# A change to a kernel

A Trainium2 kernel in raw Bass. Each change is traced through the code before it is run; then its result is given, and at the end why.

## The inputs

The reference program's inputs, by name, type and shape:

~~~text
x: float32 [16, 128, 128]
fside_BxSxS_0: float32 [16, 128, 128]
itok_B_0_5: int32 [16]
itok_B_0_2: int32 [16]
itok_B_0_7: int32 [16]
L0_cond_braak_embed: float32 [6, 128]
L0_attn_Wq: float32 [128, 128]
L0_attn_Wk: float32 [128, 128]
L0_attn_Wv: float32 [128, 128]
L0_attn_Wo: float32 [128, 128]
L0_cond2_Wi0: float32 [5, 128, 512]
L0_cond2_Wi1: float32 [5, 128, 512]
L0_cond2_Wo: float32 [5, 512, 128]
L0_cond2_sWi0: float32 [128, 512]
L0_cond2_sWi1: float32 [128, 512]
L0_cond2_sWo: float32 [512, 128]
L0_cond2_g0: float32 [256, 128]
L0_cond2_g1: float32 [128, 2]
L0_ffn_Wg: float32 [128, 8]
L0_ffn_bg: float32 [8]
L0_ffn_We: float32 [8, 128, 128]
L0_ffn_be: float32 [8, 128]
L1_cond_W1: float32 [128, 32]
L1_cond_b1: float32 [32]
L1_cond_v: float32 [32]
L1_attn_Wq: float32 [128, 128]
L1_attn_Wk: float32 [128, 128]
L1_attn_Wv: float32 [128, 256]
L1_attn_Wg: float32 [128, 256]
L1_attn_Wo: float32 [256, 128]
L1_attn_gn_weight: float32 [64]
L1_cond2_weight: float32 [8, 128, 128]
L1_cond2_bias: float32 [8, 128]
L1_ffn_w1: float32 [512, 128]
L1_ffn_b1: float32 [512]
L1_ffn_w2: float32 [128, 512]
L1_ffn_b2: float32 [128]
~~~

## The kernel

This version passes the check below. Parts that the changes do not touch are left out, as marked.

~~~python
from contextlib import ExitStack
import concourse.bass as bass
from concourse import mybir
F32 = mybir.dt.float32
BF16 = mybir.dt.bfloat16
F16 = mybir.dt.float16
FP8 = mybir.dt.float8e4
I32 = mybir.dt.int32
ALU = mybir.AluOpType
ACT = mybir.ActivationFunctionType
AX = mybir.AxisListType.X
P = 128
B = 16
NEG = -1.0e30
H0, DH0 = 16, 8
HQ = 4
QUARTERS = H0 // HQ
E0, FF = 5, 512
FC = FF // P
NE = 8
A1 = 32
H1, DV1 = 4, 64
VD = H1 * DV1
def ge(eng, sem, count):
    if isinstance(count, int) and count <= 0:
        return
    eng.wait_ge(sem, count)
def apart(eng, passed):
    eng.sem_inc(passed, 1)
def row(t):
    return slice(t, t + 1) if isinstance(t, int) else bass.ds(t, 1)
def steps(eng, lag, step):
    head = (lag + 3) // 2 * 2
    for t in range(head):
        step(t, t % 2, t // 2)
    with eng.Fori(head // 2, B // 2) as k:
        step(2 * k, 0, k)
        step(2 * k + 1, 1, k)
    for t in range(B, B + lag):
        step(t, t % 2, t // 2)
def live(t, lag):
    return not isinstance(t, int) or 0 <= t - lag < B
def layer0_attention(nc, D, on, after):
    sb, sem, bank, xx, ident, idx = on.sb, on.sem, on.bank, on.xx, on.ident, on.idx
    eb = sb("eb", [P, B, P])
    kt = sb("kt", [P, B, P])
    vs = sb("vs", [P, 2, P])
    wqk = sb("wqk", [P, 4, P])
    wv = sb("wv", [P, P])
    wo = sb("wo", [P, P])
    rope0 = sb("rope0", [P, 4, P])
    own = sb("own", [P, HQ])
    identb = sb("identb", [P, P], BF16)
    causal = sb("causal", [P, HQ, P], BF16)
    causalf = sb("causalf", [P, P])
    a_bf = sem("a_bf")
    qts = sb("qts", [P, 2, P])
    nmc = sb("nmc", [P, 2])
    pc = sb("pc", [P, 2, P])
    sumc = sb("sumc", [P, 2])
    rc = sb("rc", [P, 2])
    pn = sb("pn", [P, 2, P])
    pts = sb("pts", [P, 2, P])
    yts = sb("yts", [P, 2, P])
    rtmp = sb("rtmp", [P, 4, P])
    qkr = sb("qkr", [P, 2, 2, P])
    kbd = sb("kbd", [P, 2, HQ, P])
    va = sb("va", [P, 2, H0, DH0 + 1])
    nmh = sb("nmh", [P, 2, HQ])
    ph = sb("ph", [P, 2, HQ, P])
    pth = sb("pth", [P, 2, HQ, P])
    rh = sb("rh", [P, H0])
    ao = sb("ao", [P, P])
    aot = sb("aot", [P, P])
    s_idx, s_ident, s_x, s_xt = sem("s_idx"), sem("s_ident"), sem("s_x"), sem("s_xt")
    s_eb, s_kt, s_wqk, s_wvo, s_rope0, s_small0 = (sem(n) for n in (
        "s_eb", "s_kt", "s_wqk", "s_wvo", "s_rope0", "s_small0"))
    (a_ones, a_qt, a_s, a_max, a_exp, a_rec, a_pn, a_ptp, a_pt, a_ytp, a_yt, a_qk, a_vp, a_v, a_rt, a_rope, a_kbd,
     a_hs, a_hm, a_he, a_ht, a_hev_d, a_hev_a, a_pv, a_rh, a_ao, a_atp, a_aot, a_ow, a_x) = (sem(n) for n in (
         "a_ones", "a_qt", "a_s", "a_max", "a_exp", "a_rec", "a_pn", "a_ptp", "a_pt", "a_ytp", "a_yt", "a_qk", "a_vp",
         "a_v", "a_rt", "a_rope", "a_kbd", "a_hs", "a_hm", "a_he", "a_ht", "a_hev_d", "a_hev_a", "a_pv", "a_rh", "a_ao",
         "a_atp", "a_aot", "a_ow", "a_x"))
    s_vs = [sem("s_vs0"), sem("s_vs1")]
    block = nc.Block()
    with block:
        @block.sync
        def _(sp):
            sp.dma_start(idx[:, :, :], D["idx"]).then_inc(s_idx, 16)
            sp.dma_start(xx[:, 1], D["xt"]).then_inc(s_xt, 16)
            sp.dma_start(kt[:, :, :], D["kt"]).then_inc(s_kt, 16)
            sp.wait_ge(s_idx, 16)
            with sp.Fori(0, B) as b:
                stage = sp.value_load(idx[0:1, 0, bass.ds(b, 1)], min_val=0, max_val=5)
                sp.dma_start(eb[:, bass.ds(b, 1), :].rearrange("p o s -> p (o s)"),
                             D["braak"][bass.ds(stage, 1), :].to_broadcast([P, P])).then_inc(s_eb, 16)
            sp.dma_start(ident[:, :], D["ident"]).then_inc(s_ident, 16)
            sp.dma_start(wqk[:, :, :], D["wqk"]).then_inc(s_wqk, 16)
            sp.dma_start(wv[:, :], D["wv"]).then_inc(s_wvo, 16)
            sp.dma_start(wo[:, :], D["wo"]).then_inc(s_wvo, 16)
            sp.dma_start(rope0[:, :, :], D["rope0"]).then_inc(s_rope0, 16)
            sp.dma_start(own[:, :], D["own"]).then_inc(s_small0, 16)
            sp.dma_start(causalf[:, :], D["causal"]).then_inc(s_small0, 16)
            sp.dma_start(xx[:, 0], D["x"]).then_inc(s_x, 16)
            def step(t, p, k):
                ge(sp, a_ytp, t - 1)
                sp.dma_start(vs[:, p, :], D["v"][row(t)].rearrange("o t d -> (o t) d")).then_inc(s_vs[p], 16)
            steps(sp, 0, step)
            after(sp)
        @block.gpsimd
        def _(pool):
            pool.memset(va[:, :, :, DH0:DH0 + 1], 1.0).then_inc(a_ones, 1)
            pool.wait_ge(s_small0, 32)
            def step(t, p, k):
                ge(pool, a_rope, t + 1)
                ge(pool, a_hs, 4 * (t - 1))
                apart(pool, on.passed_pool)
                for j in range(HQ):
                    ins = pool.tensor_scalar(kbd[:, p, j, :], qkr[:, p, 1, :], own[:, j:j + 1], 1.0, ALU.mult, ALU.mult)
                ins.then_inc(a_kbd, 1)
            steps(pool, 0, step)
        @block.tensor
        def _(pe):
            pe.wait_ge(s_kt, 16)
            pe.wait_ge(s_ident, 16)
            pe.wait_ge(s_wqk, 16)
            pe.wait_ge(s_wvo, 32)
            pe.wait_ge(a_bf, 2)
            pe.wait_ge(a_ones, 1)
            def scores(h, ph_, g):
                n = 4 * h + g
                b = bank[3 + g % 2]
                ge(pe, a_he, n - 1)
                if g == 0:
                    ge(pe, a_kbd, h + 1)
                pe.matmul(b, qkr[32 * g:32 * g + 32, ph_, 0, :], kbd[32 * g:32 * g + 32, ph_, :, :],
                          start=True, stop=False)
                pe.matmul(b, identb[:, :], causal[:, :, :], start=False, stop=True).then_inc(a_hs, 1)
            def turn(h, g):
                n = 4 * h + g
                b = bank[5 + g % 2]
                ge(pe, a_he, n + 1)
                ge(pe, a_hev_d if g % 2 == 0 else a_hev_a, 2 * h + g // 2)
                for j in range(HQ):
                    ins = pe.transpose(b[:, j * P:(j + 1) * P], ph[:, g % 2, j, :], ident[:, :])
                ins.then_inc(a_ht, 1)
            def weigh(h, ph_, g):
                ge(pe, a_hev_d if g % 2 == 0 else a_hev_a, 2 * h + g // 2 + 1)
                if g == 0:
                    ge(pe, a_v, h + 1)
                    ge(pe, a_x, h)
                for j in range(HQ):
                    k = HQ * g + j
                    ins = pe.matmul(bank[7][:, k * 9:k * 9 + 9], pth[:, g % 2, j, :], va[:, ph_, k, :],
                                    start=True, stop=True)
                ins.then_inc(a_pv, 1)
            def step(t, p, k):
                c, h, o = t, t - 1, t - 2
                q = 1 - p
                if live(t, 1):
                    scores(h, q, 0)
                if live(t, 0):
                    ge(pe, a_qt, c + 1)
                    ge(pe, a_yt, c)
                    pe.matmul(bank[0][:, 0:P], qts[:, p, :], kt[:, row(c), :], start=True, stop=True).then_inc(a_s, 1)
                if live(t, 1):
                    scores(h, q, 1)
                if live(t, 2):
                    ge(pe, a_ao, o + 1)
                    pe.transpose(bank[7][:, 0:P], ao[:, :], ident[:, :]).then_inc(a_atp, 1)
                if live(t, 1):
                    turn(h, 0)
                if live(t, 2):
                    ge(pe, a_aot, o + 1)
                    pe.matmul(bank[7][:, 0:P], aot[:, :], wo[:, :], start=True, stop=True)
                    pe.matmul(bank[7][:, P:2 * P], wo[:, :], aot[:, :], start=True, stop=True).then_inc(a_ow, 1)
                if live(t, 0):
                    ge(pe, a_pn, c + 1)
                    pe.transpose(bank[0][:, 0:P], pn[:, p, :], ident[:, :]).then_inc(a_ptp, 1)
                if live(t, 1):
                    scores(h, q, 2)
                if live(t, 0):
                    ge(pe, a_pt, c + 1)
                    ge(pe, s_vs[p], 16 * (k + 1))
                    pe.matmul(bank[0][:, 0:P], vs[:, p, :], pts[:, p, :], start=True, stop=True).then_inc(a_ytp, 1)
                if live(t, 1):
                    turn(h, 1)
                    weigh(h, q, 0)
                    scores(h, q, 3)
                if live(t, 0):
                    ge(pe, a_yt, c + 1)
                    ge(pe, a_rt, c)
                    for j in range(4):
                        ins = pe.matmul(bank[2][:, j * P:(j + 1) * P], wqk[:, j, :], yts[:, p, :], start=True, stop=True)
                    ins.then_inc(a_qk, 1)
                    ge(pe, a_v, c)
                    pe.matmul(bank[1][:, 0:P], yts[:, p, :], wv[:, :], start=True, stop=True).then_inc(a_vp, 1)
                if live(t, 1):
                    turn(h, 2)
                    weigh(h, q, 1)
                    turn(h, 3)
                    weigh(h, q, 2)
                    weigh(h, q, 3)
            steps(pe, 2, step)
        @block.scalar
        def _(act):
            def exps(h, g):
                ge(act, a_hm, 4 * h + g + 1)
                ge(act, a_ht, 4 * h + g - 1)
                for j in range(HQ):
                    ins = act.activation(ph[:, g % 2, j, :], bank[3 + g % 2][:, j * P:(j + 1) * P], ACT.Exp,
                                         bias=nmh[:, g % 2, j:j + 1])
                ins.then_inc(a_he, 1)
            def turned(h, g):
                ge(act, a_ht, 4 * h + g + 1)
                ge(act, a_pv, 4 * h + g - 1)
                act.activation(pth[:, g % 2, :, :], bank[5 + g % 2], ACT.Copy).then_inc(a_hev_a, 1)
            act.preload_act_table(ACT.Exp)
            def step(t, p, k):
                c, h, o = t, t - 1, t - 2
                if live(t, 1):
                    exps(h, 0)
                if live(t, 0):
                    ge(act, a_max, c + 1)
                    ge(act, a_pn, c - 1)
                    act.activation(pc[:, p, :], bank[0][:, 0:P], ACT.Exp, bias=nmc[:, p:p + 1],
                                   accum_out=sumc[:, p:p + 1]).then_inc(a_exp, 1)
                if live(t, 2):
                    ge(act, a_atp, o + 1)
                    ge(act, a_ow, o)
                    act.activation(aot[:, :], bank[7][:, 0:P], ACT.Copy).then_inc(a_aot, 1)
                if live(t, 1):
                    exps(h, 1)
                if live(t, 0):
                    ge(act, a_ptp, c + 1)
                    ge(act, a_ytp, c - 1)
                    act.activation(pts[:, p, :], bank[0][:, 0:P], ACT.Copy).then_inc(a_pt, 1)
                if live(t, 1):
                    exps(h, 2)
                if live(t, 0):
                    ge(act, a_ytp, c + 1)
                    ge(act, a_vp, c - 1)
                    act.activation(yts[:, p, :], bank[0][:, 0:P], ACT.Copy).then_inc(a_yt, 1)
                if live(t, 1):
                    turned(h, 1)
                    exps(h, 3)
                if live(t, 0):
                    ge(act, a_vp, c + 1)
                    ge(act, a_pv, 4 * (c - 1))
                    act.activation(va[:, p, :, 0:DH0], bank[1][:, 0:P].rearrange("p (h d) -> p h d", h=H0),
                                   ACT.Copy).then_inc(a_v, 1)
                if live(t, 1):
                    turned(h, 3)
            steps(act, 2, step)
        @block.vector
        def _(dve):
            dve.wait_ge(s_ident, 16)
            dve.tensor_copy(identb[:, :], ident[:, :]).then_inc(a_bf, 1)
            dve.wait_ge(s_small0, 32)
            dve.tensor_copy(causal[:, :, :], causalf[:, :].unsqueeze(1).to_broadcast([P, HQ, P])).then_inc(a_bf, 1)
            dve.wait_ge(s_xt, 16)
            dve.wait_ge(s_eb, 16 * B)
            dve.wait_ge(s_rope0, 16)
            dve.wait_ge(s_x, 16)
            def maxima(h, g):
                ge(dve, a_hs, 4 * h + g + 1)
                ge(dve, a_he, 4 * h + g - 1)
                dve.tensor_reduce(nmh[:, g % 2, :], bank[3 + g % 2].rearrange("p (h k) -> p h k", h=HQ), AX, ALU.max,
                                  negate=True).then_inc(a_hm, 1)
            def turned(h, g):
                ge(dve, a_ht, 4 * h + g + 1)
                ge(dve, a_pv, 4 * h + g - 1)
                dve.tensor_copy(pth[:, g % 2, :, :], bank[5 + g % 2]).then_inc(a_hev_d, 1)
            def step(t, p, k):
                c, h, o = t, t - 1, t - 2
                if live(t, 0):
                    ge(dve, a_s, c - 1)
                    dve.tensor_tensor(qts[:, p, :], xx[:, 1, row(c), :], eb[:, row(c), :], ALU.add).then_inc(a_qt, 1)
                if live(t, 1):
                    maxima(h, 0)
                if live(t, 2):
                    ge(dve, a_pv, 4 * (o + 1))
                    ge(dve, a_atp, o)
                    av = bank[7][:, 0:H0 * 9].rearrange("p (h e) -> p h e", h=H0)
                    dve.reciprocal(rh[:, :], av[:, :, DH0:DH0 + 1]).then_inc(a_rh, 1)
                    ge(dve, a_rh, o + 1)
                    dve.tensor_tensor(ao[:, :].rearrange("p (h d) -> p h d", h=H0), av[:, :, 0:DH0],
                                      rh[:, :].unsqueeze(2).to_broadcast([P, H0, DH0]), ALU.mult).then_inc(a_ao, 1)
                if live(t, 0):
                    ge(dve, a_s, c + 1)
                    ge(dve, a_exp, c - 1)
                    dve.tensor_reduce(nmc[:, p:p + 1], bank[0][:, 0:P], AX, ALU.max, negate=True).then_inc(a_max, 1)
                if live(t, 1):
                    maxima(h, 1)
                if live(t, 0):
                    ge(dve, a_exp, c + 1)
                    dve.reciprocal(rc[:, p:p + 1], sumc[:, p:p + 1]).then_inc(a_rec, 1)
                    ge(dve, a_rec, c + 1)
                    ge(dve, a_ptp, c - 1)
                    dve.tensor_scalar(pn[:, p, :], pc[:, p, :], rc[:, p:p + 1], None, ALU.mult).then_inc(a_pn, 1)
                if live(t, 1):
                    turned(h, 0)
                if live(t, 2):
                    ge(dve, a_ow, o + 1)
                    both = xx[:, :, row(o), :]
                    dve.tensor_tensor(both, bank[7][:, 0:2 * P].rearrange("p (a n) -> p a n", a=2), both,
                                      ALU.add).then_inc(a_x, 1)
                if live(t, 1):
                    maxima(h, 2)
                    maxima(h, 3)
                if live(t, 0):
                    ge(dve, a_qk, c + 1)
                    ge(dve, a_rope, c)
                    dve.tensor_tensor(rtmp[:, :, :], bank[2].rearrange("p (j s) -> p j s", j=4), rope0[:, :, :],
                                      ALU.mult).then_inc(a_rt, 1)
                    ge(dve, a_rt, c + 1)
                    ge(dve, a_hs, 4 * (c - 1))
                    ge(dve, a_kbd, c - 1)
                    dve.tensor_tensor(qkr[:, p, :, :], rtmp[:, 0:4:2, :], rtmp[:, 1:4:2, :], ALU.add).then_inc(a_rope, 1)
                if live(t, 1):
                    turned(h, 2)
            steps(dve, 2, step)
def layer0_gated_ffn(nc, D, on):
    sb, sem, bank, xx, idx, load = on.sb, on.sem, on.bank, on.xx, on.idx, on.load
    ewi = sb("ewi", [P, 2, 2, FF])
# ... lines 325 to 344 left out
    with nc.Block() as block:
        @block.sync
        def _(sp):
            def step(t, p, k):
                ge(sp, b_dn[0], t - 1)
                e = sp.value_load(idx[0:1, 1, row(t)], min_val=0, max_val=E0 - 1)
                sp.dma_start(ewi[:, p, 0, :], D["ewi0"][bass.ds(e, 1)].rearrange("o d f -> (o d) f")).then_inc(s_ew[p], 16)
                sp.dma_start(ewi[:, p, 1, :], D["ewi1"][bass.ds(e, 1)].rearrange("o d f -> (o d) f")).then_inc(s_ew[p], 16)
                sp.dma_start(ewo[:, p, :, :], D["ewo"][bass.ds(e, 1)].rearrange("o p c d -> (o p) c d")).then_inc(s_ew[p], 16)
            steps(sp, 0, step)
        @block.tensor
        def _(pe):
# ... lines 357 to 370 left out
            def step(t, p, k):
                if live(t, 0):
                    up(t, 1, load["swi"])
                if live(t, 1):
                    ge(pe, b_est, t - 2)
                    down(t - 1, 1 - p, 0, ewo[:, 1 - p])
                if live(t, 0):
                    ge(pe, s_ew[p], 48 * (k + 1))
                    up(t, 0, ewi[:, p])
                if live(t, 1):
                    down(t - 1, 1 - p, 1, load["swo"])
            steps(pe, 1, step)
            pe.wait_ge(b_est, B)
            pe.matmul(bank[6][:, 0:B], load["g0"][:, 0, :], est[:, 0, :, 0], start=True, stop=False)
            pe.matmul(bank[6][:, 0:B], load["g0"][:, 1, :], est[:, 1, :, 0], start=False, stop=True).then_inc(b_g, 1)
            pe.wait_ge(b_relu, 1)
            pe.matmul(bank[7][:, 0:B], load["g1"][:, 0, :], hgate[:, :], start=True, stop=True)
            pe.matmul(bank[7][:, B:2 * B], load["g1"][:, 1, :], hgate[:, :], start=True, stop=True).then_inc(b_l, 1)
        @block.scalar
        def _(act):
            act.preload_act_table(ACT.Gelu_apprx_tanh)
            def step(t, p, k):
                for w, lag in ((1, 0), (0, 0)):
                    if live(t, lag):
                        ge(act, b_up[w], t + 1)
                        ge(act, b_hid[w], t)
                        act.activation(gel[:, w, :], bank[2 * w], ACT.Gelu_apprx_tanh).then_inc(b_gel[w], 1)
                    if w == 1 and live(t, 2):
                        o = t - 2
                        ge(act, b_dn[0], o + 1)
                        ge(act, b_dn[1], o + 1)
                        act.activation(est[:, :, row(o), :], bank[4 + p][:, 0:2 * P].rearrange("p (w s) -> p w s", w=2),
                                       ACT.Copy).then_inc(b_est, 1)
            steps(act, 2, step)
            act.preload_act_table(ACT.Exp)
            act.wait_ge(b_d, 1)
            act.activation(eg[:, :, :], dg[:, :, :], ACT.Exp).then_inc(b_e, 1)
            act.wait_ge(b_w, 1)
            for b in range(B):
                act.activation(est1[:, b, :], est[:, 1, b, :], ACT.Copy, scale=wg[:, 1, b:b + 1]).then_inc(b_sh, 1)
        @block.vector
        def _(dve):
            def step(t, p, k):
                for w in (1, 0):
                    ge(dve, b_gel[w], t + 1)
                    ge(dve, b_dn[w], t - 1)
                    dve.tensor_tensor(hid[:, p, w, :], gel[:, w, :], bank[2 * w + 1], ALU.mult).then_inc(b_hid[w], 1)
            steps(dve, 0, step)
            dve.wait_ge(b_g, 1)
            dve.tensor_scalar(hgate[:, :], bank[6][:, 0:B], 0.0, None, ALU.max).then_inc(b_relu, 1)
            dve.wait_ge(b_l, 1)
            dve.tensor_copy(lg[:, :, :], bank[7][:, 0:2 * B].rearrange("p (w b) -> p w b", w=2)).then_inc(b_lc, 1)
            dve.wait_ge(b_lc, 1)
            dve.tensor_tensor(mg[:, :], lg[:, 0, :], lg[:, 1, :], ALU.max).then_inc(b_m, 1)
            dve.wait_ge(b_m, 1)
            dve.tensor_tensor(dg[:, :, :], lg[:, :, :], mg[:, :].unsqueeze(1).to_broadcast([P, 2, B]),
# ... lines 427 to 429 left out
            dve.wait_ge(b_s, 1)
            dve.reciprocal(rg[:, :], sg[:, :]).then_inc(b_r, 1)
            dve.wait_ge(b_r, 1)
            dve.tensor_tensor(wg[:, :, :], eg[:, :, :], rg[:, :].unsqueeze(1).to_broadcast([P, 2, B]),
                              ALU.mult).then_inc(b_w, 1)
            dve.wait_ge(b_w, 1)
            for b in range(B):
                dve.wait_ge(b_sh, b + 1)
                dve.scalar_tensor_tensor(on.c2t[:, b, :], est[:, 0, b, :], wg[:, 0, b:b + 1], est1[:, b, :],
                                         ALU.mult, ALU.add).then_inc(b_c, 1)
    on.b_c = b_c
def layer0_mixture(nc, D, on):
    sb, sem, bank, xx, ident, load = on.sb, on.sem, on.bank, on.xx, on.ident, on.load
    L = sb("L", [P, B, NE])
# ... lines 444 to 479 left out
    with nc.Block() as block:
        @block.gpsimd
        def _(pool):
            def step(t, p, k):
                if live(t, 0):
                    ge(pool, c_y, t - 1)
                    pool.tensor_copy(c2s[:, p, :], on.c2t[:, row(t), :].rearrange("p o s -> p (o s)")).then_inc(c_c2, 1)
                if live(t, 2):
                    ge(pool, c_xs, t - 1)
                    pool.tensor_copy(xx[:, 0, row(t - 2), :].rearrange("p o s -> p (o s)"), xs[:, p, :]).then_inc(c_xx, 1)
            steps(pool, 2, step)
        @block.tensor
# ... lines 492 to 498 left out
            def step(t, p, k):
                if live(t, 0):
                    ge(pe, c_c2, t + 1)
                    ge(pe, c_lo, t - 1)
                    ge(pe, c_hi, t - 1)
                    for j in range(2):
                        b = bank[2 * p + j]
                        pe.matmul(b, ones3[:, :], beb[:, j * 512:(j + 1) * 512], start=True, stop=False)
                        ins = pe.matmul(b, c2s[:, p, :], load["we"][:, j * 512:(j + 1) * 512], start=False, stop=True)
                    ins.then_inc(c_y, 1)
                if live(t, 2):
                    o = t - 2
                    ge(pe, c_xs, o + 1)
                    ge(pe, c_xt, o - 1)
                    pe.transpose(bank[4 + p][:, 0:P], xs[:, p, :], ident[:, :]).then_inc(c_xp, 1)
            steps(pe, 2, step)
        @block.scalar
        def _(act):
            act.wait_ge(c_r, 1)
            act.activation(e2[:, :], dd[:, :], ACT.Exp).then_inc(c_e, 1)
            act.wait_ge(c_g, 1)
            def step(t, p, k):
                if live(t, 0):
                    ge(act, c_y, t + 1)
                    ge(act, c_ys, t - 1)
                    for e in range(4):
                        ins = act.activation(yw[:, p, e, :], bank[2 * p][:, e * P:(e + 1) * P], ACT.Copy,
                                             scale=gs[:, row(t), e:e + 1].rearrange("p o e -> p (o e)"))
                    ins.then_inc(c_lo, 1)
                if live(t, 2):
                    o = t - 2
                    ge(act, c_xp, o + 1)
                    act.activation(xx[:, 1, row(o), :], bank[4 + p][:, 0:P], ACT.Copy).then_inc(c_xt, 1)
            steps(act, 2, step)
# ... lines 533 to 618 left out
    sb, sem, bank, xx, ident, load = on.sb, on.sem, on.bank, on.xx, on.ident, on.load
# ... lines 620 to 634 left out
        def _(pool):
            def step(t, p, k):
                ge(pool, d_zp, t - 1)
                pool.tensor_copy(xd[:, p, :], xx[:, 0, row(t), :].rearrange("p o s -> p (o s)")).then_inc(d_xd, 1)
            steps(pool, 0, step)
# ... lines 640 to 706 left out
    sb, sem, bank, xx, ident, load, zt = on.sb, on.sem, on.bank, on.xx, on.ident, on.load, on.zt
# ... lines 708 to 863 left out
def layer1_quantized_ffn(nc, D, on, out):
    sb, sem, bank, xx, idx, load = on.sb, on.sem, on.bank, on.xx, on.idx, on.load
# ... lines 866 to 876 left out
    with nc.Block() as block:
        @block.sync
        def _(sp):
            def step(t, p, k):
                if live(t, 0):
                    ge(sp, f_y, t - 1)
                    e = sp.value_load(idx[0:1, 2, row(t)], min_val=0, max_val=7)
                    sp.dma_start(wsub[:, p, :], D["wsub"][bass.ds(e, 1)].rearrange("o h d -> (o h) d")).then_inc(s_ws[p], 16)
                if live(t, 2):
                    ge(sp, f_fin, t - 1)
                    sp.dma_start(out[row(t - 2)].rearrange("o s d -> (o s) d"), fin[:, p, :]).then_inc(s_out[p], 16)
            steps(sp, 2, step)
            sp.wait_ge(s_out[0], 16 * (B // 2))
            sp.wait_ge(s_out[1], 16 * (B // 2))
# ... lines 891 to 934 left out
        def _(dve):
            load.wait(dve, "quantized")
            dve.tensor_copy(wq8[:, :, :], load["w2f"][:, :, :], saturate=False).then_inc(f_q, 1)
            dve.tensor_copy(bq[:, :], load["b2f"][:, :]).then_inc(f_q, 1)
            dve.wait_ge(f_q, 2)
            def step(t, p, k):
                ge(dve, f_o, t - 1)
                ge(dve, f_fin, t - 3)
                dve.tensor_tensor(o16[:, p, :], bank[4 + p][:, 0:P], bq[:, :], ALU.add).then_inc(f_o16, 1)
                ge(dve, f_o16, t - 1)
                ge(dve, s_out[p], 16 * (k - 1))
                dve.tensor_tensor(fin[:, p, :], o16[:, p, :], xx[:, 0, row(t - 2), :].rearrange("p o s -> p (o s)"),
                                  ALU.add).then_inc(f_fin, 1)
            def lagged(t, p, k):
                if live(t, 2):
                    step(t, p, k)
            steps(dve, 2, lagged)
class Loads:
    def __init__(self, sb, sem, D):
        self.sb, self.sem, self.D, self.groups, self.sems, self.tensors = sb, sem, D, {}, {}, {}
    def add(self, group, name, shape, dt=F32):
# ... lines 956 to 959 left out
    def __getitem__(self, name):
        return self.tensors[name]
    def start(self, eng, group):
        for name in self.groups[group]:
            eng.dma_start(self.tensors[name][:], self.D[name]).then_inc(self.sems[group], 16)
    def wait(self, eng, group):
        eng.wait_ge(self.sems[group], 16 * len(self.groups[group]))
class Chip:
    pass
def build(nc, D, out, last_phase=5):
    with ExitStack() as ctx:
        on = Chip()
        on.sb = lambda name, shape, dt=F32: ctx.enter_context(nc.sbuf_tensor(name, shape, dt))
        on.sem = lambda name: ctx.enter_context(nc.semaphore(name))
        ps = ctx.enter_context(nc.psum_tensor("ps", [P, 8, 512], F32))
        on.bank = [ps[:, i, :] for i in range(8)]
        on.xx = on.sb("xx", [P, 2, B, P])
        on.ident = on.sb("ident", [P, P])
        on.idx = on.sb("idx", [1, 3, B], I32)
        on.mk = on.sb("mk", [P, B, P + 1])
        on.s_mk = on.sem("s_mk")
        on.passed_pool, on.passed_pe, on.passed_act = (on.sem(n) for n in ("passed_pool", "passed_pe", "passed_act"))
        on.c2t = on.sb("c2t", [P, B, P])
        on.zt = on.sb("zt", [P, B, P])
# ... lines 984 to 1008 left out
        load.add("quantized", "b2f", [P, P])
        def later_loads(sp):
            for group in load.groups:
                load.start(sp, group)
            with sp.Fori(0, B) as b:
                kind = sp.value_load(on.idx[0:1, 1, bass.ds(b, 1)], min_val=0, max_val=E0 - 1)
                sp.dma_start(on.mk[:, bass.ds(b, 1), :].rearrange("p o s -> p (o s)"),
                             D["masks"][bass.ds(kind, 1)].rearrange("o j l -> (o j) l")).then_inc(on.s_mk, 16)
        def phase(part, *more):
            with ExitStack() as scratch:
                on.sb = lambda name, shape, dt=F32: scratch.enter_context(nc.sbuf_tensor(name, shape, dt))
# ... lines 1020 to 1036 left out
                def _(sp):
                    for g in load.groups:
                        load.wait(sp, g)
                    sp.wait_ge(on.s_mk, 16 * B)
                    sp.dma_start(out.rearrange("b s d -> s b d"), src[:, :, :]).then_inc(s_dbg, 16)
                    sp.wait_ge(s_dbg, 16)
# ... lines 1043 to 1052 left out
    rope0 = np.stack([cos * scale, sin * scale, cos, sin], 1).astype(f)
    own = ((np.arange(P)[:, None] // DH0) % HQ == np.arange(HQ)[None]).astype(f)
    causal = np.where(np.arange(P)[None] > np.arange(P)[:, None], NEG, 0.0)
    causal = causal.astype(f)
# ... lines 1057 to 1076 left out
def layouts(i):
# ... lines 1078 to 1101 left out
    return {
        **late, "idx": np.stack([i["itok_B_0_5"], i["itok_B_0_2"], i["itok_B_0_7"]])[None],
        "x": np.transpose(i["x"], (1, 0, 2)), "xt": np.transpose(i["x"], (2, 0, 1)),
        "kt": np.transpose(i["fside_BxSxS_0"], (2, 0, 1)), "v": i["fside_BxSxS_0"],
        "braak": i["L0_cond_braak_embed"],
        "wqk": np.stack([wq, wq[:, swap], wk, wk[:, swap]], 1),
        "wv": np.transpose(i["L0_attn_Wv"]), "wo": np.transpose(i["L0_attn_Wo"]),
    }
def kernel(**inputs):
# ... lines 1111 to 1114 left out
    arrays, D = {}, {}
    for name, a in {**layouts({k: np.asarray(v) for k, v in inputs.items()}), **constants()}.items():
        a = np.ascontiguousarray(a)
        arrays[f"in_{name}"] = a
        D[name] = nc.dram_tensor(f"in_{name}", a.shape, mybir.dt.from_np(a.dtype), kind="ExternalInput").ap()
    out = nc.dram_tensor("out_0_dram", (B, P, P), F32, kind="ExternalOutput").ap()
# ... lines 1121 to 1123 left out
~~~

## The check

Each version is built for the chip and then run in the instruction-level simulator with its race detector on. The run must end, and the outputs must be finite and agree with the reference within bounds. A version can fail by a data race, a semaphore race, a deadlock, NaN or inf, wrong values, a read of memory that it has not written, or a refusal by the build. The simulator fills memory that was never written with NaN and refuses most reads of bytes that still belong to an earlier tile.

## Change 1, to the kernel above

~~~diff
--- before.py
+++ after.py
@@ -29,20 +29,21 @@
     eng.sem_inc(passed, 1)
 def row(t):
     return slice(t, t + 1) if isinstance(t, int) else bass.ds(t, 1)
-def steps(eng, lag, step):
+def steps(eng, lag, step, ahead=0):
     head = (lag + 3) // 2 * 2
+    last = (B - ahead) // 2 * 2
     for t in range(head):
         step(t, t % 2, t // 2)
-    with eng.Fori(head // 2, B // 2) as k:
+    with eng.Fori(head // 2, last // 2) as k:
         step(2 * k, 0, k)
         step(2 * k + 1, 1, k)
-    for t in range(B, B + lag):
+    for t in range(last, B + lag):
         step(t, t % 2, t // 2)
 def live(t, lag):
     return not isinstance(t, int) or 0 <= t - lag < B
-def layer0_attention(nc, D, on, after):
+def layer0_attention(nc, D, on, later_loads):
     sb, sem, bank, xx, ident, idx = on.sb, on.sem, on.bank, on.xx, on.ident, on.idx
-    eb = sb("eb", [P, B, P])
+    emb = sb("emb", [P, 6, P])
     kt = sb("kt", [P, B, P])
     vs = sb("vs", [P, 2, P])
     wqk = sb("wqk", [P, 4, P])
@@ -51,9 +52,8 @@
     rope0 = sb("rope0", [P, 4, P])
     own = sb("own", [P, HQ])
     identb = sb("identb", [P, P], BF16)
+    causalf = sb("causalf", [P, P])
     causal = sb("causal", [P, HQ, P], BF16)
-    causalf = sb("causalf", [P, P])
-    a_bf = sem("a_bf")
     qts = sb("qts", [P, 2, P])
     nmc = sb("nmc", [P, 2])
     pc = sb("pc", [P, 2, P])
@@ -65,74 +65,82 @@
     rtmp = sb("rtmp", [P, 4, P])
     qkr = sb("qkr", [P, 2, 2, P])
     kbd = sb("kbd", [P, 2, HQ, P])
-    va = sb("va", [P, 2, H0, DH0 + 1])
+    vz = sb("vz", [P, 2, H0, 32])
     nmh = sb("nmh", [P, 2, HQ])
     ph = sb("ph", [P, 2, HQ, P])
     pth = sb("pth", [P, 2, HQ, P])
-    rh = sb("rh", [P, H0])
-    ao = sb("ao", [P, P])
+    sumh = sb("sumh", [P, 2, H0])
+    rh = sb("rh", [P, H0, DH0])
+    rhs_ = sb("rhs", [P, H0])
+    rbt = sb("rbt", [P, P])
     aot = sb("aot", [P, P])
-    s_idx, s_ident, s_x, s_xt = sem("s_idx"), sem("s_ident"), sem("s_x"), sem("s_xt")
-    s_eb, s_kt, s_wqk, s_wvo, s_rope0, s_small0 = (sem(n) for n in (
-        "s_eb", "s_kt", "s_wqk", "s_wvo", "s_rope0", "s_small0"))
-    (a_ones, a_qt, a_s, a_max, a_exp, a_rec, a_pn, a_ptp, a_pt, a_ytp, a_yt, a_qk, a_vp, a_v, a_rt, a_rope, a_kbd,
-     a_hs, a_hm, a_he, a_ht, a_hev_d, a_hev_a, a_pv, a_rh, a_ao, a_atp, a_aot, a_ow, a_x) = (sem(n) for n in (
-         "a_ones", "a_qt", "a_s", "a_max", "a_exp", "a_rec", "a_pn", "a_ptp", "a_pt", "a_ytp", "a_yt", "a_qk", "a_vp",
-         "a_v", "a_rt", "a_rope", "a_kbd", "a_hs", "a_hm", "a_he", "a_ht", "a_hev_d", "a_hev_a", "a_pv", "a_rh", "a_ao",
-         "a_atp", "a_aot", "a_ow", "a_x"))
+    s_idx, s_ident, s_x, s_emb, s_wqk, s_wvo, s_rope0, s_small0 = (sem(n) for n in (
+        "s_idx", "s_ident", "s_x", "s_emb", "s_wqk", "s_wvo", "s_rope0", "s_small0"))
+    s_in = [sem("s_in_first"), sem("s_in_rest")]
     s_vs = [sem("s_vs0"), sem("s_vs1")]
-    block = nc.Block()
-    with block:
+    (a_bf, a_zero, a_qt, a_s, a_max, a_exp, a_rec, a_pn, a_ptp, a_pt, a_ytp, a_yt, a_qk, a_vp, a_v, a_rt, a_rope, a_kbd,
+     a_hs, a_hm, a_he, a_ht, a_hev_d, a_hev_a, a_pv, a_rs, a_rh, a_rbp, a_rb, a_aot, a_ow, a_x) = (sem(n) for n in (
+         "a_bf", "a_zero", "a_qt", "a_s", "a_max", "a_exp", "a_rec", "a_pn", "a_ptp", "a_pt", "a_ytp", "a_yt", "a_qk",
+         "a_vp", "a_v", "a_rt", "a_rope", "a_kbd", "a_hs", "a_hm", "a_he", "a_ht", "a_hev_d", "a_hev_a", "a_pv", "a_rs",
+         "a_rh", "a_rbp", "a_rb", "a_aot", "a_ow", "a_x"))
+    FIRST = 4
+    with nc.Block() as block:
         @block.sync
         def _(sp):
             sp.dma_start(idx[:, :, :], D["idx"]).then_inc(s_idx, 16)
-            sp.dma_start(xx[:, 1], D["xt"]).then_inc(s_xt, 16)
-            sp.dma_start(kt[:, :, :], D["kt"]).then_inc(s_kt, 16)
-            sp.wait_ge(s_idx, 16)
-            with sp.Fori(0, B) as b:
-                stage = sp.value_load(idx[0:1, 0, bass.ds(b, 1)], min_val=0, max_val=5)
-                sp.dma_start(eb[:, bass.ds(b, 1), :].rearrange("p o s -> p (o s)"),
-                             D["braak"][bass.ds(stage, 1), :].to_broadcast([P, P])).then_inc(s_eb, 16)
-            sp.dma_start(ident[:, :], D["ident"]).then_inc(s_ident, 16)
-            sp.dma_start(wqk[:, :, :], D["wqk"]).then_inc(s_wqk, 16)
-            sp.dma_start(wv[:, :], D["wv"]).then_inc(s_wvo, 16)
-            sp.dma_start(wo[:, :], D["wo"]).then_inc(s_wvo, 16)
-            sp.dma_start(rope0[:, :, :], D["rope0"]).then_inc(s_rope0, 16)
-            sp.dma_start(own[:, :], D["own"]).then_inc(s_small0, 16)
-            sp.dma_start(causalf[:, :], D["causal"]).then_inc(s_small0, 16)
-            sp.dma_start(xx[:, 0], D["x"]).then_inc(s_x, 16)
+            sp.dma_start(emb[:, :, :], D["emb"]).then_inc(s_emb, 16)
+            sp.dma_start(xx[:, 1, 0:FIRST], D["xt"][:, 0:FIRST]).then_inc(s_in[0], 16)
+            sp.dma_start(kt[:, 0:FIRST], D["kt"][:, 0:FIRST]).then_inc(s_in[0], 16)
             def step(t, p, k):
                 ge(sp, a_ytp, t - 1)
                 sp.dma_start(vs[:, p, :], D["v"][row(t)].rearrange("o t d -> (o t) d")).then_inc(s_vs[p], 16)
+                if isinstance(t, int) and t == 1:
+                    sp.dma_start(xx[:, 1, FIRST:B], D["xt"][:, FIRST:B]).then_inc(s_in[1], 16)
+                    sp.dma_start(kt[:, FIRST:B], D["kt"][:, FIRST:B]).then_inc(s_in[1], 16)
+                    sp.dma_start(xx[:, 0], D["x"]).then_inc(s_x, 16)
+                    later_loads(sp)
             steps(sp, 0, step)
-            after(sp)
         @block.gpsimd
         def _(pool):
-            pool.memset(va[:, :, :, DH0:DH0 + 1], 1.0).then_inc(a_ones, 1)
+            pool.memset(vz[:, :, :, :], 0.0).then_inc(a_zero, 1)
+            pool.wait_ge(s_idx, 16)
+            pool.wait_ge(s_emb, 16)
             pool.wait_ge(s_small0, 32)
-            def step(t, p, k):
-                ge(pool, a_rope, t + 1)
-                ge(pool, a_hs, 4 * (t - 1))
-                apart(pool, on.passed_pool)
-                for j in range(HQ):
-                    ins = pool.tensor_scalar(kbd[:, p, j, :], qkr[:, p, 1, :], own[:, j:j + 1], 1.0, ALU.mult, ALU.mult)
-                ins.then_inc(a_kbd, 1)
-            steps(pool, 0, step)
+            pool.wait_ge(s_in[0], 32)
+            def step(t, p, k):
+                if t == 3 if isinstance(t, int) else False:
+                    pool.wait_ge(s_in[1], 32)
+                if live(t, -1):
+                    c, q = t + 1, 1 - p
+                    stage = pool.value_load(idx[0:1, 0, row(c)], min_val=0, max_val=5)
+                    ge(pool, a_s, c - 1)
+                    apart(pool, on.passed_pool)
+                    pool.tensor_tensor(qts[:, q, :], xx[:, 1, row(c), :].rearrange("p o s -> p (o s)"),
+                                       emb[:, bass.ds(stage, 1), :].rearrange("p o s -> p (o s)"),
+                                       ALU.add).then_inc(a_qt, 1)
+                if live(t, 0):
+                    ge(pool, a_rope, t + 1)
+                    ge(pool, a_hs, 4 * (t - 1))
+                    apart(pool, on.passed_pool)
+                    for j in range(HQ):
+                        ins = pool.tensor_scalar(kbd[:, p, j, :], qkr[:, p, 1, :], own[:, j:j + 1], 1.0, ALU.mult, ALU.mult)
+                    ins.then_inc(a_kbd, 1)
+            step(-1, 1, -1)
+            steps(pool, 0, step, ahead=1)
         @block.tensor
         def _(pe):
-            pe.wait_ge(s_kt, 16)
+            pe.wait_ge(s_in[0], 32)
             pe.wait_ge(s_ident, 16)
             pe.wait_ge(s_wqk, 16)
             pe.wait_ge(s_wvo, 32)
             pe.wait_ge(a_bf, 2)
-            pe.wait_ge(a_ones, 1)
-            def scores(h, ph_, g):
+            def scores(h, q, g):
                 n = 4 * h + g
                 b = bank[3 + g % 2]
                 ge(pe, a_he, n - 1)
                 if g == 0:
                     ge(pe, a_kbd, h + 1)
-                pe.matmul(b, qkr[32 * g:32 * g + 32, ph_, 0, :], kbd[32 * g:32 * g + 32, ph_, :, :],
+                pe.matmul(b, qkr[32 * g:32 * g + 32, q, 0, :], kbd[32 * g:32 * g + 32, q, :, :],
                           start=True, stop=False)
                 pe.matmul(b, identb[:, :], causal[:, :, :], start=False, stop=True).then_inc(a_hs, 1)
             def turn(h, g):
@@ -143,72 +151,84 @@
                 for j in range(HQ):
                     ins = pe.transpose(b[:, j * P:(j + 1) * P], ph[:, g % 2, j, :], ident[:, :])
                 ins.then_inc(a_ht, 1)
-            def weigh(h, ph_, g):
+            def weigh(h, q, g):
                 ge(pe, a_hev_d if g % 2 == 0 else a_hev_a, 2 * h + g // 2 + 1)
                 if g == 0:
                     ge(pe, a_v, h + 1)
-                    ge(pe, a_x, h)
+                    ge(pe, a_aot, h)
                 for j in range(HQ):
-                    k = HQ * g + j
-                    ins = pe.matmul(bank[7][:, k * 9:k * 9 + 9], pth[:, g % 2, j, :], va[:, ph_, k, :],
-                                    start=True, stop=True)
+                    ins = pe.matmul(bank[7][32 * g:32 * g + 32, 0:P], vz[:, q, HQ * g + j, :], pth[:, g % 2, j, :],
+                                    start=(j == 0), stop=(j == HQ - 1), tile_position=(0, 32 * g))
                 ins.then_inc(a_pv, 1)
             def step(t, p, k):
                 c, h, o = t, t - 1, t - 2
                 q = 1 - p
+                if isinstance(t, int) and t == 3:
+                    pe.wait_ge(s_in[1], 32)
                 if live(t, 1):
                     scores(h, q, 0)
-                if live(t, 0):
-                    ge(pe, a_qt, c + 1)
-                    ge(pe, a_yt, c)
-                    pe.matmul(bank[0][:, 0:P], qts[:, p, :], kt[:, row(c), :], start=True, stop=True).then_inc(a_s, 1)
-                if live(t, 1):
-                    scores(h, q, 1)
-                if live(t, 2):
-                    ge(pe, a_ao, o + 1)
-                    pe.transpose(bank[7][:, 0:P], ao[:, :], ident[:, :]).then_inc(a_atp, 1)
-                if live(t, 1):
-                    turn(h, 0)
-                if live(t, 2):
-                    ge(pe, a_aot, o + 1)
-                    pe.matmul(bank[7][:, 0:P], aot[:, :], wo[:, :], start=True, stop=True)
-                    pe.matmul(bank[7][:, P:2 * P], wo[:, :], aot[:, :], start=True, stop=True).then_inc(a_ow, 1)
-                if live(t, 0):
-                    ge(pe, a_pn, c + 1)
-                    pe.transpose(bank[0][:, 0:P], pn[:, p, :], ident[:, :]).then_inc(a_ptp, 1)
-                if live(t, 1):
-                    scores(h, q, 2)
+                if live(t, 2):
+                    turn(o, 3)
+                    ge(pe, a_rh, o + 1)
+                    ge(pe, a_x, o)
+                    pe.transpose(bank[1][:, 0:P], rh[:, :, :].rearrange("p h d -> p (h d)"), ident[:, :]).then_inc(a_rbp, 1)
+                    weigh(o, p, 2)
                 if live(t, 0):
                     ge(pe, a_pt, c + 1)
                     ge(pe, s_vs[p], 16 * (k + 1))
                     pe.matmul(bank[0][:, 0:P], vs[:, p, :], pts[:, p, :], start=True, stop=True).then_inc(a_ytp, 1)
                 if live(t, 1):
-                    turn(h, 1)
-                    weigh(h, q, 0)
-                    scores(h, q, 3)
+                    scores(h, q, 1)
+                    turn(h, 0)
+                if live(t, 2):
+                    weigh(o, p, 3)
                 if live(t, 0):
                     ge(pe, a_yt, c + 1)
                     ge(pe, a_rt, c)
                     for j in range(4):
                         ins = pe.matmul(bank[2][:, j * P:(j + 1) * P], wqk[:, j, :], yts[:, p, :], start=True, stop=True)
                     ins.then_inc(a_qk, 1)
-                    ge(pe, a_v, c)
-                    pe.matmul(bank[1][:, 0:P], yts[:, p, :], wv[:, :], start=True, stop=True).then_inc(a_vp, 1)
+                    pe.matmul(bank[0][:, 0:P], yts[:, p, :], wv[:, :], start=True, stop=True).then_inc(a_vp, 1)
+                if live(t, 1):
+                    scores(h, q, 2)
+                    turn(h, 1)
+                    weigh(h, q, 0)
+                if live(t, -1):
+                    ge(pe, a_qt, c + 2)
+                    ge(pe, a_v, c + 1)
+                    pe.matmul(bank[0][:, 0:P], qts[:, q, :], kt[:, row(c + 1), :], start=True, stop=True).then_inc(a_s, 1)
+                if live(t, 1):
+                    scores(h, q, 3)
+                if live(t, 2):
+                    ge(pe, a_aot, o + 1)
+                    pe.matmul(bank[1][:, 0:P], aot[:, :], wo[:, :], start=True, stop=True)
+                    pe.matmul(bank[1][:, P:2 * P], wo[:, :], aot[:, :], start=True, stop=True).then_inc(a_ow, 1)
                 if live(t, 1):
                     turn(h, 2)
                     weigh(h, q, 1)
-                    turn(h, 3)
-                    weigh(h, q, 2)
-                    weigh(h, q, 3)
-            steps(pe, 2, step)
+                if live(t, -1):
+                    ge(pe, a_pn, c + 2)
+                    pe.transpose(bank[0][:, 0:P], pn[:, q, :], ident[:, :]).then_inc(a_ptp, 1)
+            step(-1, 1, -1)
+            steps(pe, 2, step, ahead=1)
         @block.scalar
         def _(act):
-            def exps(h, g):
+            act.dma_start(ident[:, :], D["ident"]).then_inc(s_ident, 16)
+            act.dma_start(wqk[:, :, :], D["wqk"]).then_inc(s_wqk, 16)
+            act.dma_start(wv[:, :], D["wv"]).then_inc(s_wvo, 16)
+            act.dma_start(wo[:, :], D["wo"]).then_inc(s_wvo, 16)
+            act.dma_start(causalf[:, :], D["causal"]).then_inc(s_small0, 16)
+            act.dma_start(own[:, :], D["own"]).then_inc(s_small0, 16)
+            act.dma_start(rope0[:, :, :], D["rope0"]).then_inc(s_rope0, 16)
+            act.wait_ge(a_zero, 1)
+            def exps(h, q, g):
                 ge(act, a_hm, 4 * h + g + 1)
                 ge(act, a_ht, 4 * h + g - 1)
+                if g == 0:
+                    ge(act, a_rs, h - 1)
                 for j in range(HQ):
                     ins = act.activation(ph[:, g % 2, j, :], bank[3 + g % 2][:, j * P:(j + 1) * P], ACT.Exp,
-                                         bias=nmh[:, g % 2, j:j + 1])
+                                         bias=nmh[:, g % 2, j:j + 1], accum_out=sumh[:, q, HQ * g + j:HQ * g + j + 1])
                 ins.then_inc(a_he, 1)
             def turned(h, g):
                 ge(act, a_ht, 4 * h + g + 1)
@@ -217,50 +237,52 @@
             act.preload_act_table(ACT.Exp)
             def step(t, p, k):
                 c, h, o = t, t - 1, t - 2
-                if live(t, 1):
-                    exps(h, 0)
-                if live(t, 0):
-                    ge(act, a_max, c + 1)
-                    ge(act, a_pn, c - 1)
-                    act.activation(pc[:, p, :], bank[0][:, 0:P], ACT.Exp, bias=nmc[:, p:p + 1],
-                                   accum_out=sumc[:, p:p + 1]).then_inc(a_exp, 1)
-                if live(t, 2):
-                    ge(act, a_atp, o + 1)
-                    ge(act, a_ow, o)
-                    act.activation(aot[:, :], bank[7][:, 0:P], ACT.Copy).then_inc(a_aot, 1)
-                if live(t, 1):
-                    exps(h, 1)
-                if live(t, 0):
-                    ge(act, a_ptp, c + 1)
-                    ge(act, a_ytp, c - 1)
-                    act.activation(pts[:, p, :], bank[0][:, 0:P], ACT.Copy).then_inc(a_pt, 1)
-                if live(t, 1):
-                    exps(h, 2)
+                q = 1 - p
+                if live(t, 2):
+                    turned(o, 3)
+                if live(t, 1):
+                    exps(h, q, 0)
                 if live(t, 0):
                     ge(act, a_ytp, c + 1)
                     ge(act, a_vp, c - 1)
                     act.activation(yts[:, p, :], bank[0][:, 0:P], ACT.Copy).then_inc(a_yt, 1)
-                if live(t, 1):
-                    turned(h, 1)
-                    exps(h, 3)
+                if live(t, 2):
+                    ge(act, a_rbp, o + 1)
+                    ge(act, a_aot, o)
+                    act.activation(rbt[:, :], bank[1][:, 0:P], ACT.Copy).then_inc(a_rb, 1)
+                if live(t, 1):
+                    exps(h, q, 1)
                 if live(t, 0):
                     ge(act, a_vp, c + 1)
                     ge(act, a_pv, 4 * (c - 1))
-                    act.activation(va[:, p, :, 0:DH0], bank[1][:, 0:P].rearrange("p (h d) -> p h d", h=H0),
-                                   ACT.Copy).then_inc(a_v, 1)
-                if live(t, 1):
-                    turned(h, 3)
-            steps(act, 2, step)
+                    for j in range(HQ):
+                        ins = act.activation(vz[:, p, j:H0:HQ, DH0 * j:DH0 * (j + 1)],
+                                             bank[0][:, 0:P].rearrange("p (g j d) -> p g j d", g=4, j=HQ)[:, :, j, :],
+                                             ACT.Copy)
+                    ins.then_inc(a_v, 1)
+                if live(t, 1):
+                    turned(h, 1)
+                    exps(h, q, 2)
+                if live(t, -1):
+                    ge(act, a_max, c + 2)
+                    ge(act, a_pn, c)
+                    act.activation(pc[:, q, :], bank[0][:, 0:P], ACT.Exp, bias=nmc[:, q:q + 1],
+                                   accum_out=sumc[:, q:q + 1]).then_inc(a_exp, 1)
+                if live(t, 1):
+                    exps(h, q, 3)
+                if live(t, -1):
+                    ge(act, a_ptp, c + 2)
+                    ge(act, a_ytp, c)
+                    act.activation(pts[:, q, :], bank[0][:, 0:P], ACT.Copy).then_inc(a_pt, 1)
+            step(-1, 1, -1)
+            steps(act, 2, step, ahead=1)
         @block.vector
         def _(dve):
             dve.wait_ge(s_ident, 16)
             dve.tensor_copy(identb[:, :], ident[:, :]).then_inc(a_bf, 1)
             dve.wait_ge(s_small0, 32)
             dve.tensor_copy(causal[:, :, :], causalf[:, :].unsqueeze(1).to_broadcast([P, HQ, P])).then_inc(a_bf, 1)
-            dve.wait_ge(s_xt, 16)
-            dve.wait_ge(s_eb, 16 * B)
             dve.wait_ge(s_rope0, 16)
-            dve.wait_ge(s_x, 16)
             def maxima(h, g):
                 ge(dve, a_hs, 4 * h + g + 1)
                 ge(dve, a_he, 4 * h + g - 1)
@@ -272,41 +294,22 @@
                 dve.tensor_copy(pth[:, g % 2, :, :], bank[5 + g % 2]).then_inc(a_hev_d, 1)
             def step(t, p, k):
                 c, h, o = t, t - 1, t - 2
-                if live(t, 0):
-                    ge(dve, a_s, c - 1)
-                    dve.tensor_tensor(qts[:, p, :], xx[:, 1, row(c), :], eb[:, row(c), :], ALU.add).then_inc(a_qt, 1)
+                q = 1 - p
+                if live(t, 2):
+                    ge(dve, a_he, 4 * (o + 1))
+                    dve.reciprocal(rhs_[:, :], sumh[:, p, :]).then_inc(a_rs, 1)
+                    ge(dve, a_rs, o + 1)
+                    ge(dve, a_rbp, o)
+                    dve.tensor_copy(rh[:, :, :], rhs_[:, :].unsqueeze(2).to_broadcast([P, H0, DH0])).then_inc(a_rh, 1)
                 if live(t, 1):
                     maxima(h, 0)
+                    maxima(h, 1)
+                    turned(h, 0)
                 if live(t, 2):
                     ge(dve, a_pv, 4 * (o + 1))
-                    ge(dve, a_atp, o)
-                    av = bank[7][:, 0:H0 * 9].rearrange("p (h e) -> p h e", h=H0)
-                    dve.reciprocal(rh[:, :], av[:, :, DH0:DH0 + 1]).then_inc(a_rh, 1)
-                    ge(dve, a_rh, o + 1)
-                    dve.tensor_tensor(ao[:, :].rearrange("p (h d) -> p h d", h=H0), av[:, :, 0:DH0],
-                                      rh[:, :].unsqueeze(2).to_broadcast([P, H0, DH0]), ALU.mult).then_inc(a_ao, 1)
-                if live(t, 0):
-                    ge(dve, a_s, c + 1)
-                    ge(dve, a_exp, c - 1)
-                    dve.tensor_reduce(nmc[:, p:p + 1], bank[0][:, 0:P], AX, ALU.max, negate=True).then_inc(a_max, 1)
-                if live(t, 1):
-                    maxima(h, 1)
-                if live(t, 0):
-                    ge(dve, a_exp, c + 1)
-                    dve.reciprocal(rc[:, p:p + 1], sumc[:, p:p + 1]).then_inc(a_rec, 1)
-                    ge(dve, a_rec, c + 1)
-                    ge(dve, a_ptp, c - 1)
-                    dve.tensor_scalar(pn[:, p, :], pc[:, p, :], rc[:, p:p + 1], None, ALU.mult).then_inc(a_pn, 1)
-                if live(t, 1):
-                    turned(h, 0)
-                if live(t, 2):
-                    ge(dve, a_ow, o + 1)
-                    both = xx[:, :, row(o), :]
-                    dve.tensor_tensor(both, bank[7][:, 0:2 * P].rearrange("p (a n) -> p a n", a=2), both,
-                                      ALU.add).then_inc(a_x, 1)
-                if live(t, 1):
-                    maxima(h, 2)
-                    maxima(h, 3)
+                    ge(dve, a_rb, o + 1)
+                    ge(dve, a_ow, o)
+                    dve.tensor_tensor(aot[:, :], bank[7][:, 0:P], rbt[:, :], ALU.mult).then_inc(a_aot, 1)
                 if live(t, 0):
                     ge(dve, a_qk, c + 1)
                     ge(dve, a_rope, c)
@@ -317,8 +320,30 @@
                     ge(dve, a_kbd, c - 1)
                     dve.tensor_tensor(qkr[:, p, :, :], rtmp[:, 0:4:2, :], rtmp[:, 1:4:2, :], ALU.add).then_inc(a_rope, 1)
                 if live(t, 1):
+                    maxima(h, 2)
+                if live(t, -1):
+                    ge(dve, a_s, c + 2)
+                    ge(dve, a_exp, c)
+                    dve.tensor_reduce(nmc[:, q:q + 1], bank[0][:, 0:P], AX, ALU.max, negate=True).then_inc(a_max, 1)
+                if live(t, 1):
+                    maxima(h, 3)
+                if live(t, -1):
+                    ge(dve, a_exp, c + 2)
+                    dve.reciprocal(rc[:, q:q + 1], sumc[:, q:q + 1]).then_inc(a_rec, 1)
+                    ge(dve, a_rec, c + 2)
+                    ge(dve, a_ptp, c)
+                    dve.tensor_scalar(pn[:, q, :], pc[:, q, :], rc[:, q:q + 1], None, ALU.mult).then_inc(a_pn, 1)
+                if live(t, 1):
                     turned(h, 2)
-            steps(dve, 2, step)
+                if live(t, 2):
+                    if isinstance(t, int) and t == 2:
+                        dve.wait_ge(s_x, 16)
+                    ge(dve, a_ow, o + 1)
+                    both = xx[:, :, row(o), :]
+                    dve.tensor_tensor(both, bank[1][:, 0:2 * P].rearrange("p (a n) -> p a n", a=2), both,
+                                      ALU.add).then_inc(a_x, 1)
+            step(-1, 1, -1)
+            steps(dve, 2, step, ahead=1)
 def layer0_gated_ffn(nc, D, on):
     sb, sem, bank, xx, idx, load = on.sb, on.sem, on.bank, on.xx, on.idx, on.load
     ewi = sb("ewi", [P, 2, 2, FF])
@@ -1103,7 +1128,7 @@
         **late, "idx": np.stack([i["itok_B_0_5"], i["itok_B_0_2"], i["itok_B_0_7"]])[None],
         "x": np.transpose(i["x"], (1, 0, 2)), "xt": np.transpose(i["x"], (2, 0, 1)),
         "kt": np.transpose(i["fside_BxSxS_0"], (2, 0, 1)), "v": i["fside_BxSxS_0"],
-        "braak": i["L0_cond_braak_embed"],
+        "emb": np.broadcast_to(i["L0_cond_braak_embed"], (P, 6, P)),
         "wqk": np.stack([wq, wq[:, swap], wk, wk[:, swap]], 1),
         "wv": np.transpose(i["L0_attn_Wv"]), "wo": np.transpose(i["L0_attn_Wo"]),
     }
~~~

### Trace

1. The diff, in order.
- `steps` gains `ahead`. `last` is 16 for ahead 0 and 14 for ahead 1. Fori becomes `(head//2, last//2)` and the tail starts at `last`.
- `eb` is replaced by `emb` [P,6,P], fed by `D["emb"]`. The semaphores are renamed and `s_in[0]`, `s_in[1]` are added. `va` becomes `vz` [P,2,16,32]; `sumh`, `rhs`, `rbt` are new and `ao` is gone.
- SP: x^T and `kt` are split at FIRST=4. The rest, `x` and `later_loads` are issued at t=1. `sp.wait_ge(s_idx, 16)` and the embedding loop are gone.
- Pool: zeroes `vz`, adds `qts` one step ahead, then makes `kbd`.
- PE: reordered. `weigh` writes bank 7 by quadrant, and bank 1 holds `rbp` and `ow`. V projection and the c+1 scores share bank 0.
- ACT: issues seven DMAs, uses `accum_out=sumh`, writes `vz` with strides, and does `pc`/`pts` ahead.
- DVE: makes reciprocals of `sumh`, the `aot` product, and the ahead max and softmax; it waits for `s_x` at t=2.
- `layouts`: `braak` becomes `emb`, broadcast to 128 rows.

2. Loop trips. Lag 2, ahead 1: head = (2+3)//2*2 = 4, static t=0..3, Fori k=2..6 gives t=4..13, tail 14..17. Lag 0, ahead 1 (Pool): head = 3//2*2 = 2, static t=0,1, Fori k=1..6 gives t=2..13, tail 14,15. Ahead 0 keeps last = 16, so the other callers are unchanged. `live(t,-1)` holds for t=-1..14, so c+1 runs 0..15: 16 `a_qt`, 16 `a_s`. Closed by those counts.

3. Are `emb` and the first input slices present before use? Pool waits `s_emb` 16, `s_in[0]` 32, `s_idx` 16 and `s_small0` 32 before its first step. `tensor_tensor` on SBUF is legal there.

4. Who orders c >= 4 on PE? `if isinstance(t, int) and t == 3: pe.wait_ge(s_in[1], 32)`. PE's head is 4, so t=3 is an int and the wait is emitted before `kt[:, row(4), :]` is read. PE closes.

5. The same on Pool: `if t == 3 if isinstance(t, int) else False: pool.wait_ge(s_in[1], 32)`. By step 2, Pool's only int values are -1, 0, 1, 14, 15. t=3 arrives as `2*k+1` with k=1 in the Fori, which is not an int. The condition is never true and no wait on `s_in[1]` is emitted on Pool. At t=3 Pool reads `xx[:, 1, row(c), :]` with c=4, bytes written by `sp.dma_start(xx[:, 1, FIRST:B], ...)`.

6. Does another path order that read? Before it Pool has waited `a_s` >= 3 (c=2, which PE issues in its t=1), `a_rope` >= 3 and `a_hs` >= 4 (from its t=2). `a_rope` 3 follows PE's t=2 projection. PE's `s_in[1]` wait stands at the head of PE's t=3, later than all of these. PE t=2 did wait `s_vs[0]` >= 32, whose second DMA was issued after the `s_in[1]` pair on SP. The Trainium skill's DMA page states that completion is not FIFO per issuing engine and that only the completion semaphore orders data, so this gives no order. The c=4 read is unordered against the DMA write. For c=5, Pool has passed `a_rope` >= 4, which comes after PE's wait, so later trips close.

7. SP and `idx`. `later_loads(sp)` runs `sp.value_load(on.idx[0:1, 1, bass.ds(b, 1)], ...)`. The old SP had `sp.wait_ge(s_idx, 16)`; the new one has none. Does anything else bring it? Before t=1 SP meets only `ge(sp, a_ytp, t - 1)` with counts -1 and 0, which `ge` drops. So the first SP wait on any engine comes at t=2, after `later_loads`. The read of `idx` is unordered against the DMA that wrote it, though both were issued by SP. The DMAs of all load groups are issued in between, which makes it likely that the 192 bytes have landed, but this is time and not order. This is a second unordered pair, and it is met earlier than step 5's.

8. `vz`: Pool's memset precedes ACT by `act.wait_ge(a_zero, 1)`, and PE reads after `a_v` h+1. Four strided copies write `vz[:, p, j:H0:HQ, 8j:8j+8]`, source [P,4,8] and destination [P,4,8]. Reuse at c waits `a_pv` >= 4(c-1), which covers head group c-2. Closed.

9. Bank 7: `weigh` writes [32g:32g+32, 0:128] with j=0 starting. The skill's PSUM page says that `first_mm` clears the bank only on the quadrants written, so the four groups do not disturb each other. The column position 32g matches the output partition. DVE reads after `a_pv` 4(o+1), and the next `weigh(h,·,0)` waits `a_aot` h. Closed.

10. Bank 0 chain: scores c+1 wait `a_v` c+1 (ACT's last read), the pn transpose waits `a_pn` c+2 (after max and exp), Y waits `a_pt`, and the V projection waits `a_yt`. Bank 1: the `rh` transpose waits `a_x` >= o; `ow` waits `a_aot`, which follows `a_rb`, ACT's read. No pair of engines is left unordered in either bank.

11. `sumh`: slot q is rewritten at h after `a_rs` >= h-1, the reciprocal for h-2. `rh` waits `a_rbp` o; `rbt` waits `a_aot` o. Each matches a depth of one or two.

12. Deadlock, middle trip t=5 (h=4, o=3): PE `turn(3,3)` needs `a_he` 16, from ACT's t=4. The `rh` transpose needs `a_rh` 4 from the head of DVE t=5. `weigh(3,·,2)` needs `a_hev_d` 8 from DVE t=4. `scores(4,2)` needs `a_he` 17. Scores c=6 need `a_v` 6; ACT reaches it after `exps(4,1)`, whose `maxima(4,1)` comes early on DVE. DVE's product needs `a_pv` 16 from `weigh(3,·,3)` and `a_rb` 4, both earlier on their engines. No cycle. First trip: `qts` 0, scores 0, max, exp, pn, transpose, `pts`, all in step(-1). Last trip: t=17 runs only lag-2 work.

13. Space: 5 KiB leaves with `eb`, about 3 KiB enters with `vz`, and `sumh`, `rh`, `rbt` are small. The caller of `layer0_attention` lies in the left-out part of `build`.

14. Weighing. Two accesses have no ordering edge on any schedule: SP's `value_load` of `idx`, and Pool's c=4 read of `xx[:, 1, 4]`. Both DMAs are issued long before their reads, so the data has probably landed and values would be right; a read of unwritten `idx` is the less likely form. With the race detector on, the missing edges should be reported as a data race.

Verdict before the run: it fails with a data race (chance of passing: 4 in 100).

### Result

The version failed with a data race.

~~~text
RaceCondition: Single-core race (core 0)
READ(idx) without proper synchronization with prior op WRITE(idx) that updates s_idx to 16, but this READ only waited on s_idx >= 0. The prior op is SDMA packets on HWDGE queue of SP (qSPDynamicHW) engines 0 (#0 on engine 0).
Prior Instruction I-52 :  SP DMACopy out=[dt.int32@idx_set:[[48, 1], [1, 48]]] in=[dt.int32@in_idx_set:[[48, 1], [1, 48]]] queue=qSPDynamicHW mode=Copy oob_is_err=True cce_op=AluOpType.bypass single_packet=False ant_dge_precooked=True  update:S[s_idx]+=16
Current Instruction I-98 :  SP TensorLoad out=[R[SP_tmp_load_idx_91]] in=[dt.int32@idx_set:R[SP_tmp_96][[48, 1], [1, 1]], dt.int32@idx_set:R[SP_tpb_base_hi][[48, 1], [1, 1]]] 
~~~

## Trying a fix

Step 7 found it: READ(idx) in I-98 is SP's `value_load` in `later_loads`, unordered against I-52, which raises `s_idx` to 16, because SP waited only for 0. SP needs that wait. Step 5's dead Pool condition, not in this message, needs a static trip before t=3.

~~~diff
--- before.py
+++ after.py
@@ -99,4 +99,5 @@
                     sp.dma_start(kt[:, FIRST:B], D["kt"][:, FIRST:B]).then_inc(s_in[1], 16)
                     sp.dma_start(xx[:, 0], D["x"]).then_inc(s_x, 16)
+                    sp.wait_ge(s_idx, 16)
                     later_loads(sp)
             steps(sp, 0, step)
@@ -109,5 +110,5 @@
             pool.wait_ge(s_in[0], 32)
             def step(t, p, k):
-                if t == 3 if isinstance(t, int) else False:
+                if isinstance(t, int) and t == 1:
                     pool.wait_ge(s_in[1], 32)
                 if live(t, -1):
~~~

SP now waits for the full 16 of `s_idx` before any `value_load`. Pool's t=1 is an int, so its wait for 32 on `s_in[1]` is emitted and precedes the c=4 read. SP issues both counted DMAs without a positive wait in front, so neither wait can close a cycle, and no space is added. The remaining risk is a fault in the reordered PSUM or Pool code that the early stop hid. Chance of passing: 87 in 100.

The patched version passed the check.

The pass confirms that SP's wait for 16 on `s_idx` closes the reported race; the patched version was not run on a chip. The new Pool wait is more order than needed, and the run does not test it alone. "needs a static trip before t=3" is false: `s_vs[0]` and `a_rope` already order the c=4 read. From t=1, so before the c=2 add, Pool now waits for the whole remainder of x^T and `kt`.

## Why change 1 failed

The deciding rule is in the Trainium skill's DMA page: data is known to have landed once the full increment has arrived, and a read is not ordered after a DMA's write merely because the same engine issued that DMA. Before the change, the `sp.wait_ge(s_idx, 16)` ahead of the embedding loop also protected SP's reads in `later_loads`. Pool's own wait holds nothing on SP. A chip would be exposed too: a stale index would pick a wrong mask, though the many DMAs in between make that improbable.

The trace in hindsight. The forecast of a data race was right, and step 7 decided it.

Step 6 is false in "so this gives no order", and step 14 in "Two accesses have no ordering edge". The skill's DMA page says a semaphore increment lands after every earlier write from that SDMA engine, across its queues. The x^T remainder and both `s_vs[0]` loads span 128 partitions, so 16 engines each. PE's t=2 wait for 32 on `s_vs[0]`, whose second load was issued later, thus covers the remainder, and `a_rope` 3 carries it to Pool. So step 6's "The c=4 read is unordered against the DMA write" is false too, and step 7's "second unordered pair" is the only one.

The t == 3 condition on Pool was dead code but no race. The patched version makes that wait live at t=1, and its pass does not show that the wait was needed.

To carry over. When a change removes or moves a block, list the waits inside it and check against them every later access that relied on them, on that engine and on the engines it signals, including accesses inside callbacks. Before calling another read unordered, check whether the full semaphore count of a later DMA from the same issuing engine, over the same SDMA engines, already covers it.
